# A change to a kernel

A Trainium2 kernel in Tile. Each change is traced through the code before it is run; then its result is given, and at the end why.

## The inputs

The reference program's inputs, by name, type and shape:

~~~text
x: float32 [4, 1024, 256]
ctx_1024: float32 [4, 64, 256]
L0_attn_W_qkv: float32 [256, 768]
L0_attn_b_qkv: float32 [768]
L0_attn_W_out: float32 [256, 256]
L0_attn_b_out: float32 [256]
L0_xattn_Wq: float32 [256, 256]
L0_xattn_bq: float32 [256]
L0_xattn_Wk: float32 [256, 256]
L0_xattn_bk: float32 [256]
L0_xattn_Wv: float32 [256, 256]
L0_xattn_bv: float32 [256]
L0_xattn_Wo: float32 [256, 256]
L0_xattn_bo: float32 [256]
L0_ffn_W_fc: float32 [1024, 256]
L0_ffn_ln_w: float32 [1024]
L0_ffn_ln_b: float32 [1024]
L0_ffn_W_proj: float32 [256, 1024]
~~~

## The kernel

This version passes the check below. Parts that the changes do not touch are left out, as marked.

~~~python
from collections import deque
from contextlib import ExitStack
import concourse.bass as bass
import concourse.tile as tile
from concourse import mybir
from concourse.masks import make_identity
from concourse._compat import with_exitstack
F32 = mybir.dt.float32
F32R = mybir.dt.float32r
DRAM = bass.MemoryType.DRAM
AF = mybir.ActivationFunctionType
ALU = mybir.AluOpType
AX = mybir.AxisListType
PSUM = bass.MemoryType.PSUM
B, S, E = 4, 1024, 256
H, D = 16, 16
SK = 64
HID = 1024
P = 128
NT = S // P
NG = 4
# ... lines 22 to 25 left out
def decoder_layer(ctx, tc, a, out):
    nc = tc.nc
    const = ctx.enter_context(tc.tile_pool(name="const", bufs=1))
    main_stack = ExitStack()
    main = main_stack.enter_context(tc.tile_pool(name="main", bufs=1))
    ordered = tc.keep_in_program_order
    def matmul(*args, **kwargs):
        ordered(nc.tensor.matmul(*args, **kwargs))
    def transpose(*args):
        ordered(nc.tensor.transpose(*args))
# ... lines 36 to 40 left out
    def load_x(b, n=1, view=x_view, slot=None):
        step = NT // n
# ... lines 43 to 48 left out
    def xs(t, n=1):
        return x_of[t // NT][:, t % NT : t % NT + n, :]
    def load_w(name, cols, late=False):
# ... lines 52 to 59 left out
    def load_row(name, cols=E):
# ... lines 61 to 65 left out
    for name in ("wq", "wk"):
        wide = main.tile([P, E // P, H, 32], F32, tag="q", name=f"{name}_in", bufs=4)
# ... lines 68 to 73 left out
    for name in ("bq", "bk"):
        t = const.tile([P, 2], F32, name=f"{name}_c")
        for g in range(NG):
            r = 64 * (g % 2)
            nc.scalar.dma_start(
                out=t[r : r + 64, g // 2 : g // 2 + 1],
                in_=a[name].rearrange("(j e) g -> g j e", e=32)[g, :, 1 : 1 + D],
            )
        bqk[name] = t
    wv = load_w("wv", E)
    bv = load_row("bv")
    bo = load_row("bo")
    xbv = load_row("xbv")
    xbo = load_row("xbo")
    ident = const.tile([P, P], F32, name="ident")
    make_identity(nc, ident)
    eps_t = const.tile([P, 1], F32, name="eps_t")
    nc.vector.memset(eps_t, LN_EPS)
    kx = const.tile([P, 2, B, 4, SK], F32, name="kx")
    vx = const.tile([P, B, H // 2, 2, 32], F32, name="vx")
# ... lines 94 to 96 left out
    mv3 = const.tile([P, B * NT, 2], F32, name="mv3")
    rs3 = const.tile([P, B * NT], F32, name="rs3")
    kept_stack = ctx.enter_context(ExitStack())
    kept_pool = kept_stack.enter_context(tc.tile_pool(name="kept", bufs=1, space=DRAM))
    x_kept = kept_pool.tile([B * S, E], F32, name="x_kept").rearrange("(t p) d -> p t d", p=P)
    post_stack = ctx.enter_context(ExitStack())
    post_pool = post_stack.enter_context(tc.tile_pool(name="post", bufs=1, side="right"))
    nm_x = post_pool.tile([P, NT // 2, 2, 32, 2], F32, name="nm_x")
    nc.gpsimd.memset(nm_x, 0.0)
    own = post_pool.tile([P, 4], F32, name="own")
    sel_x = post_pool.tile([P, 8, SK], F32R, name="sel_x")
    nm_s = main.tile([P, 4, 2, 32, 2], F32, name="nm_s")
    nc.gpsimd.memset(nm_s, 0.0)
    sel_f = post_pool.tile([P, 2, P], F32, tag="xn", name="sel_f", bufs=2)
    nc.gpsimd.memset(sel_f, 0.0)
    sel = main.tile([P, 2, P], F32R, name="sel")
    for pair in range(2):
        for n in range(2):
            c = 64 * n + 2 * pair
            for i in range(2):
                nc.vector.tensor_tensor(
                    sel_f[:, pair, :], sel_f[:, pair, :], ident[:, c + i : c + i + 1].to_broadcast([P, P]), ALU.add
                )
    nc.vector.tensor_copy(sel, sel_f)
    dram = main_stack.enter_context(tc.tile_pool(name="dram", bufs=1, space=DRAM))
    VW = H * 17 + 16
# ... lines 123 to 129 stand in the diff
    def open_psum(tag, bufs, cols):
        pool = psum_stack.enter_context(tc.tile_pool(name=f"ps_{tag}_{len(ps)}", bufs=bufs, space=PSUM))
# ... lines 132 to 138 stand in the diff
            nc.vector.bn_stats(out=st, in_=xs(t)[:, 0, :])
            nc.vector.bn_aggr(out=mv[:, i, :], in_=st)
    def ln_rstd(pool, rs, mv):
        n = mv.shape[1]
# ... lines 143 to 204 stand in the diff
    xnT_of, qk_of, split_of, m_of, pieces_of = {}, {}, {}, {}, {}
    def ln1(b):
        mv = main.tile([P, NT, 2], F32, tag="mv1", name="mv1", bufs=2)
        rs = main.tile([P, NT], F32, tag="rs1", name="rs1", bufs=2)
        for i in range(0, NT, 2):
            yield "free"
# ... lines 211 to 223 stand in the diff
            bias = bqk[name][:, c : c + 1]
# ... lines 225 to 237 stand in the diff
                    hl[:, 1, :], pq, bias, hl[:, 0, :], ALU.add, ALU.subtract
# ... lines 239 to 245 stand in the diff
        for pair in range(2):
            q = main.tile([P, S], F32R, tag="q", name="q", bufs=4)
            k = main.tile([P, S], F32R, tag="k", name="k", bufs=4)
            pairs.append((q, k))
            for t, kept, order in ((q, split_of[b, g // 2][0], (0, 0, 1, 1)), (k, split_of[b, g // 2][1], (0, 1, 0, 1))):
                for n in range(2):
                    f = 64 * (g % 2) + 32 * pair + 16 * n
                    for i, part in enumerate(order):
                        r = 64 * n + 16 * i
                        issue = nc.scalar.dma_start if u == 0 and t is k else dma
                        issue(out=t[r : r + 16, :].bitcast(F32), in_=kept[part, f : f + 16, :])
# ... lines 257 to 277 stand in the diff
        for half in range(2):
            order = [(t, pair) for t in range(half * 4, half * 4 + 4) for pair in range(2)]
            if u == 0 and half == 0:
                order.sort(key=lambda at: at[1])
            for t, pair in order:
                q, k = qk_of[u][pair]
                for kh in range(2):
                    sides = [ps["score"]() for _ in range(2)]
                    for n, pm in enumerate(sides):
                        r = slice(64 * n, 64 * n + 64)
                        matmul(
                            pm, lhsT=q[r, t * P : (t + 1) * P],
                            rhs=k[r, kh * 512 : (kh + 1) * 512], start=True, stop=True,
                        )
                    for n, pm in enumerate(sides):
                        nc.vector.tensor_reduce(
                            mx[:, t, 2 * pair + n : 2 * pair + n + 1, kh], pm, AX.X, ALU.max
                        )
                    yield
            sl = slice(half * 4, half * 4 + 4)
            nm = main.tile([P, 4, NG], F32, tag="nm", name="nm", bufs=2)
            nc.vector.tensor_reduce(nm, mx[:, sl, :, :], AX.X, ALU.max, negate=True)
            by_side = nm.rearrange("p t (a n) -> p t n a", a=2)
            dst = nm_s[:, :, :, 0:2, :]
# ... lines 302 to 315 stand in the diff
        wide = post_pool.tile([P, 2, 512], F32, tag=tag, name=f"{name}_in")
        dma(out=wide, in_=a[name].rearrange("(c p) f -> p c f", p=P))
        for i in range(2):
            heads = wide[:, i, :].rearrange("p (c q s n e) -> p c s q n e", c=2, q=2, s=2, n=2)
            for c in range(2):
                for s in range(2):
                    nc.gpsimd.tensor_copy(
                        dst[:, i, 128 * c + 64 * s : 128 * c + 64 * s + 64].rearrange(
                            "p (q n e) -> p q n e", q=2, n=2
                        ),
                        heads[:, c, s, :, :, 1 : 1 + D],
                    )
    def head_columns(name):
        t = const.tile([P, 2], F32, name=name)
        src = a[name].rearrange("(s n e) (c q) -> s q n e c", s=2, n=2, q=2)
        for s in range(2):
            for q in range(2):
                r = 64 * s + 32 * q
# ... lines 334 to 342 stand in the diff
            dma(out=t, in_=a[name].rearrange("(c p) f -> p c f", p=P))
        nc.vector.tensor_reduce(own, ident.rearrange("p (s j i) -> p j s i", s=2, j=4), AX.XY, ALU.add)
        one = post_pool.tile([P, 32], F32, tag="one", name="one")
        nc.vector.tensor_reduce(one, ident.rearrange("p (s h l) -> p h s l", s=2, l=2), AX.XY, ALU.add)
# ... lines 347 to 373 stand in the diff
                nc.vector.tensor_tensor(
                    vx[r, b, :, n, 1 : 1 + D],
# ... lines 376 to 399 stand in the diff
        for i in range(0, NT, 2):
            yield "free"
            ln_stats(post_pool, mv, [(i + n, t0 + i + n) for n in range(2)])
        yield "free Sqrt"
        ln_rstd(post_pool, rs, mv)
# ... lines 405 to 422 stand in the diff
                        matmul(
                            pm[s][:, c * 256 : (c + 1) * 256], lhsT=q2[r, c, t * P : (t + 1) * P],
                            rhs=kx[r, c, b, :, :].rearrange("p j k -> p (j k)"), start=True, stop=True,
                        )
                for s in range(2):
                    nc.vector.tensor_reduce(
                        nm[:, t, s, :], pm[s].rearrange("p (h k) -> p h k", k=SK), AX.X, ALU.max,
                        negate=True,
                    )
            yield "free"
# ... lines 433 to 451 stand in the diff
                    matmul(
                        pe[p], lhsT=kx[r, c, b, 2 * q : 2 * q + 2, :].rearrange("p n k -> p (n k)"),
                        rhs=q2[r, c, :], start=True, stop=False,
                    )
                for p, r in sides:
                    matmul(
                        pe[p], lhsT=sel_x[r, 2 * g : 2 * g + 2, :].rearrange("p n k -> p (n k)"),
                        rhs=mT[r, :], start=False, stop=True,
                    )
                yield "free Exp"
                ex = post_pool.tile([P, 2, 512], F32, tag="xn2T", name="ex")
# ... lines 463 to 472 stand in the diff
                        rhs=ex[:, j // 2, :], start=True, stop=True,
# ... lines 474 to 486 stand in the diff
            yield "free"
            ln_stats(post_pool, mv3[:, sl, :], [(i + n, t0 + i + n) for n in range(2)])
        yield "free Sqrt"
        ln_rstd(post_pool, rs3[:, sl], mv3[:, sl, :])
        if b < B - 1:
# ... lines 492 to 550 stand in the diff
        dma(
            out=flat.rearrange("p (c f) -> p c f", c=w.shape[1]),
            in_=a[name].rearrange("(c p) f -> p c f", p=P),
        )
        n = flat.shape[1]
        parts = [slice(i, i + 512) for i in range(0, n, 512)]
        part = main.tile([P, len(parts)], F32, tag="part", name="part")
        for i, cols in enumerate(parts):
            yield "free"
            nc.vector.tensor_reduce(
                part[:, i : i + 1], flat[:, cols], AX.X, ALU.add, apply_absolute_value=True
# ... lines 562 to 570 stand in the diff
        nc.vector.tensor_scalar(thr[:, 1:2], thr[:, 0:1], -0.5, None, ALU.mult)
        nc.vector.tensor_scalar(thr[:, 0:1], thr[:, 0:1], 0.5, None, ALU.mult)
        for cols in parts:
            yield "free"
            neg = main.tile([P, 512], F32, tag="hl", name="neg", bufs=2)
            nc.vector.tensor_scalar(neg, flat[:, cols], thr[:, 1:2], None, ALU.is_lt)
            nc.vector.scalar_tensor_tensor(
# ... lines 578 to 598 stand in the diff
    late = {}
    def late_loads():
        for name in ("xbk", "xbq"):
            late[name] = head_columns(name)
            yield
        for name in ("lnw", "lnb"):
            late[name] = load_columns(name, HID // P)
        yield
        for name in ("wo", "xwo"):
            late[name] = load_w(name, E, late=True)
            yield
        late["xwq"] = const.tile([P, 2, E], F32, name="xwq")
        by_head(late["xwq"], "xwq", "xn2T")
        yield
    def weigh(u, half, kb, exps, acc):
        b, g = divmod(u, NG)
        for j in range(NG):
            h = NG * g + j
            matmul(
                acc[32 * j : 32 * j + 32, :], lhsT=v_sb[b % 3][:, kb, h * 17 : h * 17 + 32],
                rhs=exps[j // 2][:, j % 2, :], start=kb == 0, stop=kb == NT - 1,
            )
        if kb < NT - 1:
            return
        oT = post_pool.tile([P, 512], F32, tag="oT", name="oT", bufs=2)
        nc.scalar.copy(oT, acc)
        def finish():
            pairs = att_of.setdefault(b, [])
# ... lines 627 to 639 stand in the diff
    due.add(project(0, 1), 4)
    for i in range(18):
        next(tops)
        if i % 3 == 2 and i < 15:
            due.step()
    due.credit = 0.0
# ... lines 646 to 648 left out
    def scores(u, half, kb, pair):
        q, k = qk_of[u][pair]
        pe = [ps["score"]() for _ in range(2)]
        sides = [(n, slice(64 * n, 64 * n + 64)) for n in range(2)]
        for n, r in sides:
            matmul(
                pe[n], lhsT=k[r, kb * P : (kb + 1) * P], rhs=q[r, half * 512 : (half + 1) * 512],
                start=True, stop=False,
            )
        for n, r in sides:
            matmul(
                pe[n], lhsT=sel[r, pair, :], rhs=m_of[u][half][r, :], start=False, stop=True,
            )
        ex = main.tile([P, 2, 512], F32, tag="exp", name="exp", bufs=4)
        for n in range(2):
            nc.scalar.activation(ex[:, n, :], pe[n], AF.Exp)
# ... lines 665 to 686 stand in the diff
                if step == 0:
                    while pieces_of.get(divmod((u + 1) // 2, NG // 2)) != 4:
                        due.step()
                    fetching = fetch(u + 1)
                next(fetching)
# ... lines 692 to 712 stand in the diff
        urgent.popleft()()
    psum_stack.close()
# ... lines 715 to 720 stand in the diff
    wfc, wproj = ternaries
    ffn = ctx.enter_context(tc.tile_pool(name="ffn", bufs=1))
    out_view = out.rearrange("(t p) d -> p t d", p=P)
    h_of = {}
    NH = NT // 2
    def widen(i):
        t0 = i * NH
        xh = ffn.tile([P, 2, NH * P], F32R, tag="xh", name="xh", bufs=2)
# ... lines 729 to 735 stand in the diff
        h = ffn.tile([P, NH, HID], F32, tag="h", name="h", bufs=2)
        mv = ffn.tile([P, NH, 2], F32, tag="mvh", name="mvh", bufs=2)
        rs = ffn.tile([P, NH], F32, tag="rsh", name="rsh", bufs=2)
        h_of[i] = h
        for t in range(NH):
            yield "Gelu"
            ph = ps["wide"]()
            for half in range(2):
                for k in range(4):
                    c, part = divmod(k, 2)
                    matmul(
                        ph[:, half, :], lhsT=(xl, xh)[part][:, c, t * P : (t + 1) * P],
                        rhs=wfc[:, c, half * 512 : (half + 1) * 512], start=k == 0, stop=k == 3,
                    )
            nc.scalar.activation(h[:, t, :], ph.rearrange("p a f -> p (a f)"), AF.Gelu)
            st = ffn.tile([P, 2, 6], F32, tag="bnh", name="bnh", bufs=3)
            for half in range(2):
                nc.vector.bn_stats(out=st[:, half, :], in_=h[:, t, half * 512 : (half + 1) * 512])
            nc.vector.bn_aggr(out=mv[:, t, :], in_=st)
        yield "Sqrt"
        ln_rstd(ffn, rs, mv)
        nmr = ffn.tile([P, NH], F32, tag="nmr", name="nmr", bufs=2)
        nc.vector.scalar_tensor_tensor(nmr, mv[:, :, 0], -1.0, rs, ALU.mult, ALU.mult)
        for t in range(0, NH, 2):
            nc.vector.tensor_scalar(
                h[:, t, :], h[:, t, :], mv[:, t, 0:1], rs[:, t : t + 1], ALU.subtract, ALU.mult
            )
            nc.scalar.activation(
                h[:, t + 1, :], h[:, t + 1, :], AF.Identity, bias=nmr[:, t + 1 : t + 2],
                scale=rs[:, t + 1 : t + 2],
            )
    def narrow(i):
        h = h_of.pop(i)
        t0 = i * NH
        py = ps["wide"]()
# ... lines 771 to 777 stand in the diff
                hl = ffn.tile([P, 512], F32R, tag="hl", name="hl", bufs=4)
                w = late["lnw"][:, c : c + 1]
                nc.scalar.activation(hT, pt, AF.Copy, scale=w)
                nc.vector.scalar_tensor_tensor(hl, pt, w, hT.bitcast(F32), ALU.mult, ALU.subtract)
                parts.append((hl, hT))
            if c >= 2:
                for k, part in enumerate(parts[c - 2]):
                    for n in range(NH):
                        matmul(
                            py[:, n // 2, n % 2 * E : (n % 2 + 1) * E], lhsT=part[:, n * P : (n + 1) * P],
                            rhs=wproj[:, c - 2, :], start=c == 2 and k == 0 and n % 2 == 0,
                            stop=c == HID // P + 1 and k == 1 and n % 2 == 1,
                        )
            if 0 < c < HID // P + 1:
                yield ""
        for n in range(2):
            rows = xs(t0 + 2 * n, 2)
            nc.vector.tensor_tensor(
                rows, rows, py[:, n, :].rearrange("p (n d) -> p n d", n=2), ALU.add
            )
            dma(out=out_view[:, t0 + 2 * n : t0 + 2 * n + 2, :], in_=rows)
        if i == 1:
            load_x(2, view=x_kept, slot=1)
    class Source:
        def __init__(self, gen, start, places):
            self.gen, self.tag, self.places = gen, "", [start + at for at in places]
        def step(self):
            self.tag = next(self.gen, None)
            self.places.pop(0)
        def __bool__(self):
            return self.tag is not None
    WIDE, NARROW = (-6, -4, 0, 1, 4, 7, 8), (2, 3, 5, 6, 9, 11, 13, 14, 15)
    halves = 2 * B
# ... lines 811 to 817 stand in the diff
            exps += "Exp" in tag
            tag = next(last, None)
            continue
        sources = []
        if wides:
            i = halves - len(wides)
            first = len(wides[0].places) <= len(WIDE) - 2
            late_x = i >= 2 * (B - 1) and tag is not None
            full = first and len(narrows) > halves + 1 - i
            apart = exps % NG and tag is not None and wides[0].tag in ("Gelu", "Sqrt")
            if not (late_x or full or apart):
                sources.append(wides[0])
        if narrows and len(narrows) > len(wides):
            sources.append(narrows[0])
# ... lines 832 to 834 left out
        source.step()
        if not source:
            (wides if source in wides else narrows).pop(0)
    psum_stack.close()
def _padded_heads(np, w, first=0.0):
    out = np.zeros((*w.shape[:-1], H, 32), w.dtype)
    out[..., 1 : 1 + D] = w.reshape(*w.shape[:-1], H, D)
    out[..., 0] = first
    return out.reshape(*w.shape[:-1], H * 32)
def kernel(**inputs):
# ... lines 845 to 849 left out
    def by_group(v, first=0.0):
        return _padded_heads(np, v, first).reshape(NG, P).T
    laid = {
        "x": i["x"].reshape(B * S, E),
        "ctx": i["ctx_1024"].reshape(B * SK, E).T,
        "wq": _padded_heads(np, w_qkv[:, 0:E]),
        "wk": _padded_heads(np, w_qkv[:, E : 2 * E]),
        "wv": w_qkv[:, 2 * E :],
        "bq": by_group(b_qkv[0:E]),
        "bk": by_group(b_qkv[E : 2 * E], 1.0),
        "bv": b_qkv[2 * E :],
        "wo": i["L0_attn_W_out"],
        "bo": i["L0_attn_b_out"],
        "xwq": _padded_heads(np, i["L0_xattn_Wq"].T),
        "xwk": _padded_heads(np, i["L0_xattn_Wk"].T),
# ... lines 865 to 886 left out
~~~

## The check

Each version is built for the chip and then run in the instruction-level simulator with its race detector on. The run must end, and the outputs must be finite and agree with the reference within bounds. A version can fail by a data race, a semaphore race, a deadlock, NaN or inf, wrong values, a read of memory that it has not written, or a refusal by the build. The simulator fills memory that was never written with NaN and refuses most reads of bytes that still belong to an earlier tile. Tile gives a tile its slot at its first write; tiles of one tag take their slots in the order in which the code first writes them, while other ready work may be reordered; a deadlock over slots is found when the kernel is built.

## Change 1, to the kernel above

~~~diff
--- before.py
+++ after.py
@@ -123,7 +123,7 @@
     v_sb = []
     for i in range(3):
         t = (const if i else main).tile([P, NT, VW], F32, tag=f"v_sb{i}", name=f"v_sb{i}")
-        nc.gpsimd.memset(t, 1.0)
+        nc.gpsimd.memset(t, 16.0)
         v_sb.append(t)
     psum_stack = ctx.enter_context(ExitStack())
     ps = {}
@@ -132,7 +132,51 @@
         ps[tag] = lambda: pool.tile(cols, F32, tag=tag, name=f"ps_{tag}")
     open_psum("score", 5, [P, 512])
     open_psum("acc", 1, [P, 512])
-    open_psum("misc", 2, [P, 512])
+    open_psum("pair", 1, [P, 2, 512])
+    state = {"split": False, "pair": None, "bank": 2, "whole": "score"}
+    def bank():
+        if not state["split"]:
+            return ps[state["whole"]]()
+        if state["bank"] == 2:
+            state.update(pair=ps["pair"](), bank=0)
+        state["bank"] += 1
+        return state["pair"][:, state["bank"] - 1, :]
+    def two_banks():
+        if not state["split"]:
+            return [ps[state["whole"]]() for _ in range(2)]
+        state["bank"] = 2
+        pair = ps["pair"]()
+        return [pair[:, n, :] for n in range(2)]
+    def product(out, terms, start=True, stop=True):
+        n = len(terms)
+        strips = [slice(32 * j, 32 * j + 32) for j in range(4)] if state["split"] else [slice(0, P)]
+        for i, (lhsT, rhs) in enumerate(terms):
+            for r in strips:
+                matmul(
+                    out[r, :], lhsT=lhsT[:, r], rhs=rhs, start=start and i == 0,
+                    stop=stop and i == n - 1,
+                )
+    def turned(blocks):
+        n = len(blocks)
+        if not state["split"]:
+            pt = bank()
+            for i, block in enumerate(blocks):
+                transpose(pt[:, i * P : (i + 1) * P], block, ident)
+            return pt[:, 0 : n * P].rearrange("p (r b i) -> p r b i", r=1, i=P)
+        state["bank"] = 2
+        pair = ps["pair"]()
+        for i, block in enumerate(blocks):
+            for r in range(2):
+                side = slice(64 * r, 64 * r + 64)
+                transpose(pair[:, r, i * 64 : (i + 1) * 64], block[side, :], ident[side, side])
+        return pair[:, :, 0 : n * 64].rearrange("p r (b i) -> p r b i", i=64)
+    def turned_tokens(copy, src, n):
+        step = min(n, 4) if state["split"] else 2
+        for k0 in range(0, n, step):
+            v = turned([src(c, k0 + k) for c in range(2) for k in range(step)])
+            copy(slice(k0 * P, (k0 + step) * P), v.rearrange("p r (c k) i -> p r c k i", c=2))
+    def by_side(dst, v):
+        return dst.rearrange("p c (k r i) -> p r c k i", r=v.shape[1], i=v.shape[-1])
     def ln_stats(pool, mv, blocks):
         for i, t in blocks:
             st = pool.tile([P, 6], F32, tag="bn", name="bn", bufs=3)
@@ -143,62 +187,54 @@
         sd = pool.tile([P, n], F32, tag="sd", name="sd", bufs=2)
         nc.scalar.activation(sd, mv[:, :, 1], AF.Sqrt, bias=eps_t[:, 0:1])
         nc.vector.reciprocal(out=rs, in_=sd)
-    def ln_transposed(pool, dst, mv, rs, i, t, rest=None):
-        xn = pool.tile([P, 2, E], F32, tag="xn", name="xn", bufs=2)
+    def ln_normalised(pool, mv, rs, i, t, n):
+        xn = pool.tile([P, n, E], F32, tag="xn", name="xn", bufs=2)
+        for k in range(n):
+            nc.vector.tensor_scalar(
+                xn[:, k, :], xs(t + k)[:, 0, :], mv[:, i + k, 0:1], rs[:, i + k : i + k + 1],
+                ALU.subtract, ALU.mult,
+            )
+        return xn
+    def ln_transposed(dst, xn, rest=None):
+        def copy(tokens, v):
+            to = by_side(dst[:, :, tokens], v)
+            nc.scalar.copy(to, v)
+            if rest is not None:
+                nc.vector.tensor_tensor(by_side(rest[:, :, tokens], v), v, to.bitcast(F32), ALU.subtract)
+        turned_tokens(copy, lambda c, k: xn[:, k, c * P : (c + 1) * P], xn.shape[1])
+    def add_row(t, row, n=2):
+        for t in range(t, t + n, 2):
+            nc.gpsimd.tensor_tensor(
+                xs(t, 2), xs(t, 2),
+                row.rearrange("p (o d) -> p o d", o=1).to_broadcast([P, 2, E]), ALU.add,
+            )
+    def head_proj(dst, w, bias, g, src, cols):
+        pq = bank()
+        product(pq, [(w[:, c, g * P : (g + 1) * P], src[:, c, cols]) for c in range(2)])
+        nc.scalar.activation(dst, pq, AF.Identity, bias=bias[:, g : g + 1])
+    def normalised(dst, acc_sb):
+        v = turned([acc_sb[:, n * P : (n + 1) * P] for n in range(4)])
+        sides = v.shape[1]
+        r = post_pool.tile([P, sides, 4 * NG // sides, 1], F32, tag="r", name="r", bufs=3)
+        for side in range(sides):
+            heads = v[:, side, :, :].rearrange("p t (j e) -> p (t j) e", e=32)
+            nc.vector.reciprocal(out=r[:, side, :, :], in_=heads[:, :, 0:1])
+        for side in range(sides):
+            heads = v[:, side, :, :].rearrange("p t (j e) -> p t j e", e=32)
+            n = NG // sides
+            nc.vector.tensor_tensor(
+                dst[:, :, side * n : (side + 1) * n, :], heads[:, :, :, 1 : 1 + D],
+                r[:, side, :, :].rearrange("p (t j) o -> p t j o", t=4).to_broadcast([P, 4, n, D]), ALU.mult,
+            )
+    def transposed_blocks(src, n):
+        t = post_pool.tile([P, 2, n * P], F32, tag="ao", name="ao")
+        turned_tokens(lambda tokens, v: nc.scalar.copy(by_side(t[:, :, tokens], v), v), src, n)
+        return t
+    def out_proj(ao, k0, w, t):
+        py = bank()
         for n in range(2):
-            nc.vector.tensor_scalar(
-                xn[:, n, :], xs(t + n)[:, 0, :], mv[:, i + n, 0:1], rs[:, i + n : i + n + 1],
-                ALU.subtract, ALU.mult,
-            )
-        pt = ps["misc"]()
-        for c in range(2):
-            for n in range(2):
-                transpose(
-                    pt[:, (2 * c + n) * P : (2 * c + n + 1) * P], xn[:, n, c * P : (c + 1) * P], ident
-                )
-        nc.scalar.copy(dst, pt.rearrange("p (c n) -> p c n", c=2))
-        if rest is not None:
-            nc.vector.tensor_tensor(
-                rest, pt.rearrange("p (c n) -> p c n", c=2), dst.bitcast(F32), ALU.subtract
-            )
-    def add_row(t, row):
-        nc.gpsimd.tensor_tensor(
-            xs(t, 2), xs(t, 2),
-            row.rearrange("p (o d) -> p o d", o=1).to_broadcast([P, 2, E]), ALU.add,
-        )
-    def head_proj(dst, w, bias, g, src, cols):
-        pq = ps["misc"]()
-        for c in range(2):
-            matmul(
-                pq, lhsT=w[:, c, g * P : (g + 1) * P], rhs=src[:, c, cols], start=c == 0, stop=c == 1
-            )
-        nc.scalar.activation(dst, pq, AF.Identity, bias=bias[:, g : g + 1])
-    def normalised(dst, acc_sb, factor):
-        pt = ps["misc"]()
-        for n in range(4):
-            transpose(pt[:, n * P : (n + 1) * P], acc_sb[:, n * P : (n + 1) * P], ident)
-        heads = pt.rearrange("p (t j e) -> p t j e", t=4, j=NG)
-        r = post_pool.tile([P, 4, NG, 1], F32, tag="r", name="r", bufs=3)
-        nc.vector.reciprocal(out=r, in_=heads[:, :, :, 0:1])
-        if factor != 1.0:
-            nc.vector.tensor_scalar(r, r, factor, None, ALU.mult)
-        nc.vector.tensor_tensor(dst, heads[:, :, :, 1 : 1 + D], r.to_broadcast([P, 4, NG, D]), ALU.mult)
-    def transposed_pair(src):
-        pt = ps["misc"]()
-        for c in range(2):
-            for n in range(2):
-                transpose(pt[:, (2 * c + n) * P : (2 * c + n + 1) * P], src(c, n), ident)
-        t = post_pool.tile([P, 2, 2 * P], F32, tag="ao", name="ao", bufs=2)
-        nc.scalar.copy(t, pt.rearrange("p (c n) -> p c n", c=2))
-        return t
-    def out_proj(ao, w, t):
-        py = ps["misc"]()
-        for n in range(2):
-            for c in range(2):
-                matmul(
-                    py[:, n * E : (n + 1) * E], lhsT=ao[:, c, n * P : (n + 1) * P], rhs=w[:, c, :],
-                    start=c == 0, stop=c == 1,
-                )
+            cols = slice((k0 + n) * P, (k0 + n + 1) * P)
+            product(py[:, n * E : (n + 1) * E], [(ao[:, c, cols], w[:, c, :]) for c in range(2)])
         nc.vector.tensor_tensor(
             xs(t, 2), xs(t, 2), py.rearrange("p (n d) -> p n d", n=2), ALU.add
         )
@@ -211,13 +247,14 @@
             ln_stats(main, mv, [(i + n, b * NT + i + n) for n in range(2)])
         yield "free"
         ln_rstd(main, rs, mv)
-        yield
         xnT = main.tile([P, 2, S], F32, tag="xnT", name="xnT")
+        for i in range(0, NT, 4):
+            yield "free"
+            xn = ln_normalised(post_pool, mv, rs, i, b * NT + i, 4)
+            add_row(b * NT + i, bo, 4)
+            yield "rows"
+            ln_transposed(xnT[:, :, i * P : (i + 4) * P], xn)
         xnT_of[b] = xnT
-        for i in range(0, NT, 2):
-            ln_transposed(post_pool, xnT[:, :, i * P : (i + 2) * P], mv, rs, i, b * NT + i)
-            add_row(b * NT + i, bo)
-            yield
     def project(b, c):
         parts = split_of[b, c] = []
         for name, w in (("bq", wq), ("bk", wk)):
@@ -225,13 +262,12 @@
             kept = dram.tile([2, P, S], F32, tag=f"kept_{name}", name=f"kept_{name}", bufs=6)
             parts.append(kept)
             for half in range(2):
+                yield "cols+"
                 cols = slice(half * 512, (half + 1) * 512)
-                pq = ps["misc"]()
-                for i in range(2):
-                    matmul(
-                        pq, lhsT=w[:, i, c * P : (c + 1) * P], rhs=xnT_of[b][:, i, cols],
-                        start=i == 0, stop=i == 1,
-                    )
+                pq = bank()
+                product(
+                    pq, [(w[:, i, c * P : (c + 1) * P], xnT_of[b][:, i, cols]) for i in range(2)]
+                )
                 hl = main.tile([P, 2, 512], F32, tag="hl", name="hl", bufs=2)
                 nc.scalar.activation(hl[:, 0, :].bitcast(F32R), pq, AF.Identity, bias=bias)
                 nc.vector.scalar_tensor_tensor(
@@ -239,7 +275,6 @@
                 )
                 dma(out=kept[:, :, cols].rearrange("l p t -> p l t"), in_=hl)
                 pieces_of[b, c] = pieces_of.get((b, c), 0) + 1
-                yield
     def fetch(u):
         b, g = divmod(u, NG)
         pairs = qk_of[u] = []
@@ -257,21 +292,19 @@
             yield
     def values(b):
         for i in range(0, NT, 2):
-            pv = ps["misc"]()
+            yield "cols+"
+            pv = bank()
             for n in range(2):
-                for c in range(2):
-                    matmul(
-                        pv[:, n * E : (n + 1) * E],
-                        lhsT=xnT_of[b][:, c, (i + n) * P : (i + n + 1) * P], rhs=wv[:, c, :],
-                        start=c == 0, stop=c == 1,
-                    )
-            for n in range(2):
-                nc.vector.tensor_tensor(
-                    v_sb[b % 3][:, i + n, 0 : H * 17].rearrange("p (h e) -> p h e", e=17)[:, :, 1:17],
-                    pv[:, n * E : (n + 1) * E].rearrange("p (h e) -> p h e", h=H),
-                    bv.rearrange("p (h e) -> p h e", h=H), ALU.add,
+                tokens = slice((i + n) * P, (i + n + 1) * P)
+                product(
+                    pv[:, n * E : (n + 1) * E],
+                    [(xnT_of[b][:, c, tokens], wv[:, c, :]) for c in range(2)],
                 )
-            yield
+            nc.vector.tensor_tensor(
+                v_sb[b % 3][:, i : i + 2, 0 : H * 17].rearrange("p n (h e) -> p n h e", e=17)[:, :, :, 1:17],
+                pv.rearrange("p (n h e) -> p n h e", n=2, h=H),
+                bv.rearrange("p (o h e) -> p o h e", o=1, h=H).to_broadcast([P, 2, H, D]), ALU.add,
+            )
     def maxima(u):
         mx = main.tile([P, NT, NG, 2], F32, tag="mx", name="mx", bufs=2)
         m_of[u] = []
@@ -302,14 +335,9 @@
             nc.vector.tensor_copy(dst[:, :, :, :, 0].bitcast(F32R), by_side)
             nc.vector.tensor_tensor(dst[:, :, :, :, 1], by_side, dst[:, :, :, :, 0], ALU.subtract)
             yield
-            pt = ps["misc"]()
-            for n in range(4):
-                transpose(
-                    pt[:, n * P : (n + 1) * P],
-                    nm_s[:, n, :, :, :].rearrange("p n a l -> p (n a l)"), ident,
-                )
+            v = turned([nm_s[:, n, :, :, :].rearrange("p n a l -> p (n a l)") for n in range(4)])
             mT = main.tile([P, 512], F32R, tag="mT", name="mT", bufs=3)
-            nc.scalar.copy(mT, pt)
+            nc.scalar.copy(mT.rearrange("p (k r i) -> p r k i", r=v.shape[1], k=4), v)
             m_of[u].append(mT)
             yield
     def by_head(dst, name, tag):
@@ -334,9 +362,10 @@
                 dma(out=t[r : r + 32, :], in_=src[s, q, :, 1 : 1 + D, :])
         return t
     def context():
-        wk_x = post_pool.tile([P, 2, 256], F32, tag="ao", name="xwk", bufs=2)
+        yield "free"
+        wk_x = post_pool.tile([P, 2, 256], F32, tag="ao", name="xwk")
         by_head(wk_x, "xwk", "q2")
-        yield
+        yield "free"
         tmp = post_pool.tile([P, 4, NG * NG * D], F32, tag="attx", name="ctx_in")
         wv_x, cT = tmp[:, 0:2, :], tmp[:, 2:4, :]
         for t, name in ((wv_x, "xwv"), (cT, "ctx")):
@@ -347,27 +376,26 @@
         nc.vector.tensor_copy(
             sel_x, one[:, 0:8].rearrange("p (h o) -> p h o", o=1).to_broadcast([P, 8, SK])
         )
-        yield
         for c in range(2):
-            pk = ps["misc"]()
-            for i in range(2):
-                matmul(
-                    pk[:, 0 : B * SK], lhsT=wk_x[:, i, c * P : (c + 1) * P], rhs=cT[:, i, :],
-                    start=i == 0, stop=i == 1,
-                )
+            yield "cols+"
+            pk = bank()
+            product(
+                pk[:, 0 : B * SK], [(wk_x[:, i, c * P : (c + 1) * P], cT[:, i, :]) for i in range(2)]
+            )
             for j in range(4):
                 nc.vector.tensor_scalar(
                     kx[:, c, :, j, :], pk[:, 0 : B * SK].rearrange("p (b k) -> p b k", b=B),
                     late["xbk"][:, c : c + 1], own[:, j : j + 1], ALU.add, ALU.mult,
                 )
-            yield
         for b in range(B):
-            pv = ps["misc"]()
-            for n in range(2):
-                for c in range(2):
+            yield "cols+"
+            pv = bank()
+            for c in range(2):
+                for j in range(4):
+                    k = b * SK + 32 * (j % 2)
                     matmul(
-                        pv[64 * n : 64 * n + 64, 0:E], lhsT=cT[:, c, b * SK : (b + 1) * SK],
-                        rhs=wv_x[:, c, :], start=c == 0, stop=c == 1,
+                        pv[32 * j : 32 * j + 32, 0:E], lhsT=cT[:, c, k : k + 32], rhs=wv_x[:, c, :],
+                        start=c == 0, stop=c == 1,
                     )
             for n in range(2):
                 r = slice(64 * n, 64 * n + 64)
@@ -376,24 +404,19 @@
                     pv[r, 0:E].rearrange("p (h n e) -> p h n e", n=2, e=D)[:, :, n, :],
                     xbv[r, :].rearrange("p (h n e) -> p h n e", n=2, e=D)[:, :, n, :], ALU.add,
                 )
-            yield
     att_of = {}
     def post(b):
         t0 = b * NT
         pairs = att_of.pop(b)
         def projected(src, w, first, n):
-            ao = []
-            for i in range(n + 1):
-                if i:
-                    yield "+"
-                if i < n:
-                    ao.append(transposed_pair(lambda c, k: src(c, 2 * i + k)))
-                if 0 < i < n:
-                    yield "+"
-                if i:
-                    out_proj(ao.pop(0), w, first + 2 * (i - 1))
+            for i in range(0, n, 4):
+                yield "rows+" if i else "rows"
+                ao = transposed_blocks(lambda c, k: src(c, i + k), 4)
+                for k in (0, 2):
+                    yield "cols+" if k else "cols"
+                    out_proj(ao, k, w, first + i + k)
         yield from projected(
-            lambda c, t: pairs[c][:, t, :, :].rearrange("p g d -> p (g d)"), late["wo"], t0, NT // 2
+            lambda c, t: pairs[c][:, t, :, :].rearrange("p g d -> p (g d)"), late["wo"], t0, NT
         )
         mv = post_pool.tile([P, NT, 2], F32, tag="mv2", name="mv2")
         rs = post_pool.tile([P, NT], F32, tag="rs2", name="rs2")
@@ -405,18 +428,19 @@
         for half in range(2):
             h0 = half * 4
             xnT = post_pool.tile([P, 2, 512], F32, tag="xn2T", name="xn2T")
-            for i in range(0, 4, 2):
-                yield "+" if i else ""
-                ln_transposed(post_pool, xnT[:, :, i * P : (i + 2) * P], mv, rs, h0 + i, t0 + h0 + i)
-                add_row(t0 + h0 + i, xbo)
+            yield "free"
+            xn = ln_normalised(post_pool, mv, rs, h0, t0 + h0, 4)
+            add_row(t0 + h0, xbo, 4)
+            yield "rows"
+            ln_transposed(xnT, xn)
             q2 = post_pool.tile([P, 2, 512], F32, tag="q2", name="q2")
             for c in range(2):
-                yield "+" if c else ""
+                yield "cols+" if c else "cols"
                 head_proj(q2[:, c, :], late["xwq"], late["xbq"], c, xnT, slice(0, 512))
             nm = post_pool.tile([P, 4, 2, 8], F32, tag="nm2", name="nm2")
             for t in range(4):
                 yield "rows"
-                pm = [ps["misc"]() for _ in range(2)]
+                pm = two_banks()
                 for c in range(2):
                     for s in range(2):
                         r = slice(64 * s, 64 * s + 64)
@@ -433,19 +457,15 @@
             dst = nm_x[:, :, :, 0:8, :]
             nc.vector.tensor_copy(dst[:, :, :, :, 0].bitcast(F32R), nm)
             nc.vector.tensor_tensor(dst[:, :, :, :, 1], nm, dst[:, :, :, :, 0], ALU.subtract)
-            yield ""
-            pt = ps["misc"]()
-            for t in range(4):
-                transpose(
-                    pt[:, t * P : (t + 1) * P], nm_x[:, t, :, :, :].rearrange("p s h l -> p (s h l)"), ident
-                )
+            yield "rows"
+            v = turned([nm_x[:, t, :, :, :].rearrange("p s h l -> p (s h l)") for t in range(4)])
             mT = post_pool.tile([P, 512], F32R, tag="mTx", name="mTx")
-            nc.scalar.copy(mT, pt)
+            nc.scalar.copy(mT.rearrange("p (k r i) -> p r k i", r=v.shape[1], k=4), v)
             att = post_pool.tile([P, 4, NG, NG * D], F32, tag="attx", name="attx")
             before = None
             for g in range(NG):
-                yield "rows"
-                pe = [ps["misc"]() for _ in range(2)]
+                yield "rows+" if g else "rows"
+                pe = two_banks()
                 c, q = divmod(g, 2)
                 sides = [(p, slice(64 * p, 64 * p + 64)) for p in range(2)]
                 for p, r in sides:
@@ -463,10 +483,10 @@
                 for p in range(2):
                     nc.scalar.activation(ex[:, p, :], pe[p], AF.Exp, scale=0.25)
                 if before is not None:
-                    yield ""
+                    yield "rows"
                     normalised(*before)
                 yield "cols"
-                pa = ps["misc"]()
+                pa = bank()
                 for j in range(NG):
                     matmul(
                         pa[32 * j : 32 * j + 32, :], lhsT=vx[:, b, 2 * g + j // 2, j % 2, :],
@@ -474,13 +494,12 @@
                     )
                 oT = post_pool.tile([P, 512], F32, tag="oT", name="oT", bufs=2)
                 nc.scalar.copy(oT, pa)
-                before = att[:, :, g, :].rearrange("p t (j e) -> p t j e", j=NG), oT, 1.0
-            yield ""
+                before = att[:, :, g, :].rearrange("p t (j e) -> p t j e", j=NG), oT
+            yield "rows"
             normalised(*before)
-            yield ""
             yield from projected(
                 lambda c, t: att[:, t, 2 * c : 2 * c + 2, :].rearrange("p g d -> p (g d)"),
-                late["xwo"], t0 + h0, 2,
+                late["xwo"], t0 + h0, 4,
             )
         sl = slice(t0, t0 + NT)
         for i in range(0, NT, 2):
@@ -492,59 +511,55 @@
             dma(out=x_kept[:, sl, :], in_=x_of[b])
     class Line:
         def __init__(self):
-            self.work, self.end, self.credit, self.tag = deque(), 0, 0.0, ""
+            self.work, self.end, self.credit, self.tag, self.slot = deque(), 0, 0.0, None, -2
         def add(self, gen, pieces):
             self.work.append([gen, pieces])
+            if len(self.work) == 1:
+                self.advance()
+        def advance(self):
+            while self.work:
+                self.tag = next(self.work[0][0], None)
+                if self.tag is not None:
+                    return
+                self.work.popleft()
         def grow(self, now):
             left = sum(max(pieces, 1) for _, pieces in self.work)
             self.credit = min(self.credit + left / max(self.end - now, 1), 3.0) if left else 0.0
-        def step(self):
-            self.credit -= 1.0
-            while self.work:
-                head = self.work[0]
-                try:
-                    self.tag = next(head[0]) or ""
-                    head[1] -= 1
-                    return
-                except StopIteration:
-                    self.work.popleft()
-                    self.tag = ""
+        def step(self, free=0.0):
+            if "free" not in self.tag or free:
+                self.credit -= 1.0
+                self.work[0][1] -= 1
+            self.advance()
         def flush(self):
             while self.work:
                 self.step()
             self.credit = 0.0
-    urgent, due, later = deque(), Line(), Line()
-    def beside_weighing():
-        for line in (due, later):
-            if "free" in line.tag and line.credit >= 1.0:
-                line.step()
-        if "cols" in later.tag and later.credit >= 0.5:
-            later.step()
-    def between():
-        if "rows" in later.tag and later.credit >= 0.5 and not urgent:
-            later.step()
-            if "free" in later.tag:
-                later.step()
-            return
-        banks = 2
-        if urgent:
-            urgent.popleft()()
-            banks -= 1
-        tags = ("", "+")
-        while banks and due.credit + later.credit >= 1.0:
-            lines = [due] if due.work and "free" not in due.tag else []
-            if later.work and later.tag in tags:
-                lines.append(later)
+    urgent, due, later, aside = deque(), Line(), Line(), Line()
+    slots = [0]
+    def fill(kind, n):
+        slots[0] += 1
+        state["bank"] = 2
+        for line in (due, later, aside):
+            if line.work and "free" in line.tag and (line is not aside or line.credit >= 1.0):
+                line.step(line is aside)
+        while n and due.credit + later.credit + aside.credit >= 1.0:
+            lines = [
+                line for line in (due, later, aside)
+                if line.work and kind in line.tag
+                and ("+" in line.tag or line.slot < slots[0] - (kind == "rows"))
+            ]
             if not lines:
                 break
             line = max(lines, key=lambda line: line.credit)
             line.step()
-            banks -= 1
-            if line is later:
-                tags = ("+",)
+            line.slot = slots[0]
+            if line.work and "Exp" in line.tag:
+                line.step()
+            n -= 1
     ternaries = []
     yrow = const.tile([P, E], F32, name="yrow")
     def ternary(name, *shape):
+        yield "free"
         w = const.tile([P, *shape], F32R, tag=f"v_sb{1 + len(ternaries)}", name=f"{name}_3")
         ternaries.append(w)
         flat = main.tile([P, 2 * HID], F32, tag="xnT", name="raw")
@@ -562,9 +577,9 @@
             )
         ones = main.tile([P, P], F32, tag="rs1", name="ones", bufs=2)
         nc.vector.memset(ones, 1.0)
-        yield ""
-        pt = ps["misc"]()
-        matmul(pt[:, 0 : len(parts)], lhsT=ones, rhs=part, start=True, stop=True)
+        yield "cols"
+        pt = bank()
+        product(pt[:, 0 : len(parts)], [(ones, part)])
         thr = main.tile([P, 2], F32, tag="thr", name="thr")
         nc.vector.tensor_reduce(thr[:, 0:1], pt[:, 0 : len(parts)], AX.X, ALU.add)
         nc.vector.tensor_scalar(thr[:, 0:1], thr[:, 0:1], 1.0 / (P * n), GAMMA_EPS, ALU.mult, ALU.add)
@@ -578,21 +593,17 @@
                 w.rearrange("p c f -> p (c f)")[:, cols], flat[:, cols], thr[:, 0:1], neg,
                 ALU.is_gt, ALU.subtract,
             )
+    def bias_row():
         yield "free"
-    def bias_row():
         wide = main.tile([P, HID // P, P], F32, tag="hl", name="lnb_wide", bufs=2)
         nc.gpsimd.tensor_copy(
             wide, late["lnb"].rearrange("p (c o) -> p c o", o=1).to_broadcast([P, HID // P, P])
         )
-        yield ""
-        pt = ps["misc"]()
-        for c in range(HID // P):
-            matmul(
-                pt[:, 0:E], lhsT=wide[:, c, :], rhs=ternaries[1].bitcast(F32)[:, c, :],
-                start=c == 0, stop=c == HID // P - 1,
-            )
+        yield "cols"
+        pt = bank()
+        w = ternaries[1].bitcast(F32)
+        product(pt[:, 0:E], [(wide[:, c, :], w[:, c, :]) for c in range(HID // P)])
         nc.vector.tensor_copy(yrow, pt[:, 0:E])
-        yield
     def run(gen):
         for _ in gen:
             pass
@@ -627,13 +638,14 @@
             if g % 2 == 0 and half == 0:
                 pairs.append(post_pool.tile([P, NT, 2, NG * D], F32, tag="att", name="att", bufs=3))
             dst = pairs[g // 2][:, half * 4 : half * 4 + 4, g % 2, :]
-            normalised(dst.rearrange("p t (j e) -> p t j e", j=NG), oT, 1.0 / 16.0)
+            normalised(dst.rearrange("p t (j e) -> p t j e", j=NG), oT)
             if g == NG - 1 and half == 1:
                 later.add(post(b), POST)
         urgent.append(finish)
-    POST = 77
+    POST = 52
     run(ln1(0))
     run(project(0, 0))
+    state["split"] = True
     run(fetch(0))
     tops = (None for u in range(NU) for _ in maxima(u))
     due.add(values(0), 4)
@@ -665,22 +677,22 @@
         return ex
     for u in range(NU):
         b, g = divmod(u, NG)
-        due.end = later.end = 2 * NT * NG * (b + 1)
+        due.end = later.end = aside.end = 2 * NT * NG * (b + 1)
         if g == 0:
             if b == 0:
-                later.add(context(), 8)
+                later.add(context(), 6)
             for n in ((1, 2), (), (3,), ())[b]:
                 if n > 1:
                     load_x(n)
-                due.add(ln1(n), 10)
+                due.add(ln1(n), 2)
                 due.add(project(n, 0), 4)
                 due.add(project(n, 1), 4)
                 due.add(values(n), 4)
             if b == B - 1:
                 load_x(0, view=x_kept, slot=1)
-                due.add(ternary("wfc", 2, HID), 10)
-                due.add(ternary("wproj", HID // P, E), 10)
-                due.add(bias_row(), 2)
+                aside.add(ternary("wfc", 2, HID), 10)
+                aside.add(ternary("wproj", HID // P, E), 10)
+                aside.add(bias_row(), 2)
         for step in range(2 * NT):
             half, kb = divmod(step, NT)
             if step < 2 and u + 1 < NU:
@@ -692,21 +704,29 @@
             next(loading, None)
             due.grow(2 * NT * u + step)
             later.grow(2 * NT * u + step)
+            aside.grow(2 * NT * u + step)
             exps = [scores(u, half, kb, 0)]
             next(tops, None)
             if pending is not None:
                 if pending[2] == 0:
                     acc = ps["acc"]()
                 weigh(*pending, acc)
-            beside_weighing()
+            fill("cols", 2)
             exps.append(scores(u, half, kb, 1))
             next(tops, None)
-            between()
+            if kb == NT - 1:
+                fill("rows", 0)
+            elif urgent:
+                fill("rows", 0)
+                urgent.popleft()()
+            else:
+                fill("rows", 1)
             if step % 4 == 3:
                 next(tops, None)
             pending = (u, half, kb, exps)
         if g == NG - 1:
             due.flush()
+            aside.flush()
             later.flush()
     weigh(*pending, acc)
     while urgent:
@@ -715,6 +735,7 @@
     main_stack.close()
     open_psum("wide", 2, [P, 2, 512])
     open_psum("misc", 4, [P, 512])
+    state.update(split=False, whole="misc")
     assert len(later.work) == 1
     last = later.work.popleft()[0]
     load_x(1, view=x_kept, slot=2)
@@ -729,7 +750,8 @@
         xl = ffn.tile([P, 2, NH * P], F32R, tag="xl", name="xl", bufs=2)
         for t in range(0, NH, 2):
             cols = slice(t * P, (t + 2) * P)
-            ln_transposed(ffn, xh[:, :, cols], mv3, rs3, t0 + t, t0 + t, rest=xl[:, :, cols])
+            xn = ln_normalised(ffn, mv3, rs3, t0 + t, t0 + t, 2)
+            ln_transposed(xh[:, :, cols], xn, rest=xl[:, :, cols])
             add_row(t0 + t, yrow)
             if t == 0:
                 yield ""
@@ -771,7 +793,7 @@
         parts = []
         for c in range(HID // P + 2):
             if c < HID // P:
-                pt = ps["misc"]()
+                pt = bank()
                 for n in range(NH):
                     transpose(pt[:, n * P : (n + 1) * P], h[:, n, c * P : (c + 1) * P], ident)
                 hT = ffn.tile([P, 512], F32R, tag="hT", name="hT", bufs=4)
@@ -811,7 +833,7 @@
     wides = [Source(widen(i), 16 * i, WIDE) for i in range(halves)]
     narrows = [Source(narrow(i), 16 * (i + 1), NARROW) for i in range(halves)]
     exps = turn = 0
-    tag = ""
+    tag = later.tag
     while tag is not None or narrows:
         turn += 1
         if tag is not None and turn % 2:
~~~

### Trace

1. The hunks, in the diff's order.
 - The `v_sb` memset changes from 1.0 to 16.0.
 - PSUM: the two `misc` banks become one `pair` tile `[P, 2, 512]`. New helpers: `bank`, `two_banks`, `product`, `turned`, `turned_tokens`, `by_side`.
 - `ln_normalised` and `ln_transposed` are split apart; tag `xn` grows to `[P, 4, E]`. `normalised` loses `factor`; tag `ao` is `[P, 2, 512]` with one buffer.
 - `ln1`, `project`, `values`, `maxima`, `context` and `post` use the helpers, and all of them but `maxima` yield before each piece.
 - `Line` advances eagerly; `fill` replaces `beside_weighing`/`between`; a third line `aside` carries the ternaries.
 - The start sets `split` to True. The tail sets `split=False, whole="misc"` and begins from `later.tag`.

2. PSUM total: score 5, acc 1, pair 1 × 2 banks, so 8 banks. Before the split, `bank()` takes `ps["score"]`, which exists. In the tail, wide is 2 × 2 and misc is 4, again 8. Each `[P, 512]` fp32 slice is exactly one 2 KiB bank.

3. Denominator: column `h*17` of `v_sb` now holds 16, so accumulator row 0 of a head is 16·sum. The reciprocal is 1/(16·sum), which equals the removed `tensor_scalar` by 1/16. `values` writes only columns 1:17 of each 17, so the 16s survive. Cross attention uses `vx` and had factor 1.0, so it does not change.

4. `turned`, split, 4 blocks: for r=1 the input is `block[64:128, :]` with `ident[64:128, 64:128]`. The result is `[128, 64]` at `pair[:, 1, i*64]`. Do two row tiles meet in one bank? The Trainium skill's PSUM page says different row tiles may not write one bank at the same time. Here r=0 always writes bank 0 of the pair and r=1 bank 1. `two_banks` does the same by side (`pm[s]`, `pe[p]`).

5. Index check for the maxima: `mT.rearrange("p (k r i) -> p r k i", r=2, k=4)` gives i=64, and v is `[P,2,4,64]`. The source rows are tokens, so token = 128k+64r+i, as written. For `normalised` the source rows are (j e), so side r holds heads 2r and 2r+1. `heads` is `[P, 8, 32]`, r is `[P, 2, 8, 1]`, and dst is `side*2:(side+1)*2`. With sides=1: 16 reciprocals and n=4. Both agree.

6. `turned_tokens`, split, n=4: eight blocks × 64 = 512 columns per bank. Block order is c outer, k inner, matching `(c k)`. The destination has free dims r (64), c (1024 in `xnT`), k (128), i: four free dims for a ScalarE copy. Is that encodable? The Trainium skill's SBUF page describes a 4-D layout of step/count pairs beside a separate partition count; four free dims fit that. VectorE's `tensor_tensor` is named with three 3-D patterns. The `rest` form runs only in the tail with r=1, where k and i are contiguous, leaving at most three. In `values` the dims are n, h, e: three. In `normalised`, t, j, e: three.

7. `product`, split: four 32-column stationary strips write `out[32j:32j+32]`. `start` on each strip's first term clears only that bank × quadrant, and terms are the outer loop, so strip j gets start at i=0 and accumulates at i=1. A second product in the same bank (`out_proj`, n=1) clears bits when the first half's group is already finished; data stays. The calls go through `matmul`, which keeps program order.

8. `context` values: j=3 reads keys at `b*64 + 32` into partitions 96:128. The removed code put key 32..63 at 96..127 for n=1. They are the same.

9. Can a pair slot deadlock? With one slot, every old user must finish without needing a later pair. `bank()` sets `bank=0`, then 1, then 2. `turned` and `two_banks` set 2, so no later `bank()` returns a half of a superseded tile. All readers are coded before the next yield except `pe`, read after `yield "free Exp"`. In `fill`, `if line.work and "Exp" in line.tag: line.step()` issues these reads at once, and `flush` steps one line through. The tail has four separate misc tiles, and the Exp reads need nothing from later PE work.

10. Can `xn` deadlock? ln1 (due) and post (later) may each hold one between "free" and "rows"; there are two buffers, and each consumes its tile before making another. `sel_f` was consumed earlier. For `ao` with one buffer, the two `out_proj` calls precede the next `transposed_blocks`. For `oT` with two, post holds one, since `normalised(*before)` precedes the next. The weighing copy is made with kb=7 pending, during the kb=0 step, and finished in that same step by `urgent.popleft()()`.

11. Eager advance: `add` runs a generator to its first yield if it is the only one in its line. `ternary` and `bias_row` yield first, so `const.tile(... v_sb1)` is not reached at u=12 before the pending weigh of b=2, which precedes the first fill. `len(ternaries)` is read in turn, 0 then 1. `raw` takes tag `xnT`: due was flushed at the end of b=2 and nothing is added to it at b=3. `project` yields after creating `kept`, before any write.

12. Empty lines: `advance` sets `tag=None`, and every `in line.tag` is guarded by `line.work`. The first trips run 5 due steps: 4 values and 1 project. At u=1, `pieces_of` for (0,1) must be 4; the three steps still missing are run by `fill` during u=0. At u=3, (1,0) is needed; it was added to due at u=0 and is done by then. The loop ends.

13. New reads: `late["xbk"]` is set by the first `next(loading, None)` in step 0, if `loading` is that generator (its creation is left out). Context reaches its "cols+" pieces only after two fills. `xs` rows: `add_row` follows the `tensor_scalar` reads of all four blocks, an order Tile tracks. In `maxima` the local `by_side` shadows the helper, but `maxima` never calls the helper.

14. Tail: `later.add(post(3))` has run to its first "rows", before any PSUM use, so switching `split` afterwards is safe. `tag = later.tag` keeps that tag. `assert len(later.work) == 1` holds: post(2) is flushed and post(3) is added by the last urgent call. `widen` passes n=2, and `narrow` uses `bank()` as a misc tile.

15. Space: `xn` gains 2 × 2048 = 4096 bytes; `ao` stays 4096. The total cannot be formed from the printed lines, so that remains a small risk.

16. Weighing: no fault follows. The riskiest new access is the pair of 64-row transposes into one PSUM tile, closed by `pair[:, r, ...]` giving each row tile its own bank. The residual risks are space and the four-dimensional ScalarE copy. The forecast is a pass.

Verdict before the run: it passes the check (chance of passing: 79 in 100).

### Result

The version passed the check.

## Why change 1 passed

A near version deadlocked:

~~~text
DeadlockException: Deadlock detected!
Tile oT_4978 (needed by I-4979, InstTensorCopy from kernel.py::635) is waiting for a slot of tag 'oT' (without tag= or offset=, a tile's tag is its name) of pool 'post' (bufs=2); all of that tag's slots are held by oT_4849, oT_4932.
Tile q_5335 (needed by I-5337, InstDMACopy from kernel.py::37) is waiting for a slot of tag 'q' (without tag= or offset=, a tile's tag is its name) of pool 'main' (bufs=4); all of that tag's slots are held by q_3714, q_3782, q_4560, q_4628.
If the tiles on a line above must be live at the same time, raise bufs= for their tag or give some of them another tag.
  line 905, in kernel: with tile.TileContext(nc) as tc:
~~~

From that version to this one:

~~~diff
--- before.py
+++ after.py
@@ -465,5 +465,5 @@
             before = None
             for g in range(NG):
-                yield "rows"
+                yield "rows+" if g else "rows"
                 pe = two_banks()
                 c, q = divmod(g, 2)
@@ -483,4 +483,7 @@
                 for p in range(2):
                     nc.scalar.activation(ex[:, p, :], pe[p], AF.Exp, scale=0.25)
+                if before is not None:
+                    yield "rows"
+                    normalised(*before)
                 yield "cols"
                 pa = bank()
@@ -492,7 +495,4 @@
                 oT = post_pool.tile([P, 512], F32, tag="oT", name="oT", bufs=2)
                 nc.scalar.copy(oT, pa)
-                if before is not None:
-                    yield "rows+"
-                    normalised(*before)
                 before = att[:, :, g, :].rearrange("p t (j e) -> p t j e", j=NG), oT
             yield "rows"
~~~

The easiest place to break is tag `oT`, with `bufs=2`, shared by `post` and `weigh`. Here `yield "rows"` and `normalised(*before)` stand before `yield "cols"` and `nc.scalar.copy(oT, pa)`. So `post` holds at most one `oT` at any yield, and `weigh`'s `nc.scalar.copy(oT, acc)` finds the second slot.

The near version copied the new `oT` first and then reached `yield "rows+"` before normalising the old one. Two tiles were then live across a yield. If the weighing ended there, its copy was a third first write. The message fits: `oT_4978` waits while `oT_4849` and `oT_4932` hold both slots. Counted from the hunk headers, line 635 is `nc.scalar.copy(oT, acc)`, so the waiter is `weigh`'s. The message names no code for the holders, but `weigh`'s earlier tile is read by `finish` in its own step, which leaves the two of `post`.

The releasing transposes are coded later than that copy and behind `finish`'s transposes, which `ordered` keeps in program order, so the wait closes a cycle. The `q_5335` line is likely a consequence of the stalled scores. The rule comes from the message and the code: first writes of a tag beyond `bufs` need an earlier release. The build found it, so no program reached a chip.

The trace in hindsight. The forecast was right. Step 10 decided it: "post holds one, since `normalised(*before)` precedes the next", with the weighing copy finished in its own step. One step has a wrong pairing. Step 11 guards "`const.tile(... v_sb1)`" against "the pending weigh of b=2", but that weigh reads `v_sb[b % 3]`, tag `v_sb2`, which `wproj` takes; `v_sb1` was last read for b=1. Its conclusion stands, since `ternary` yields before allocating. Step 13 rested on the left-out creation of `loading`. The pass settles step 15's open space total and, for the build and simulator only, step 6's four-dimensional ScalarE copy.

To carry over. When generator pieces that share a tile tag are interleaved, count the tiles each one holds at every yield, add the other users' next first write, and compare with `bufs`. Moving a consumer past the next producer and a yield raises that count by one.
